# A change to a kernel

A Trainium2 kernel in raw Bass. Each change is traced through the code before it is run; then its result is given, and at the end why.

## The reference

~~~python
import numpy as np
import jax
import jax.numpy as jnp
def _softmax(x, axis=-1):
    return jax.nn.softmax(x, axis=axis)
def _gelu(x):
    return jax.nn.gelu(x, approximate=True)
def _silu(x):
    return jax.nn.silu(x)
def _sigmoid(x):
    return jax.nn.sigmoid(x)
def _layernorm(x, axis=-1, eps=1e-05):
    m = jnp.mean(x, axis=axis, keepdims=True)
    v = jnp.var(x, axis=axis, keepdims=True)
    return (x - m) / jnp.sqrt(v + eps)
def _scatter_add(tgt, idx, src, axis=0):
    return tgt.at[idx].add(src)
def _segment_sum(src, seg, n):
    return jax.ops.segment_sum(src, seg, n)
kernel_name = 'mk_lm_tower_d1_tok_ids768_r4_343781'
def setup_inputs(seed: int=0):
    np.random.seed(seed)
    _w = jnp.asarray
    def _rec_inputs():
        import jax
        import jax.numpy as jnp
        _rk = jax.random.key(seed)
        x = jax.random.randint(jax.random.fold_in(_rk, 1), (8, 1024), 0, 12564, jnp.int32)
        return x
    x = _rec_inputs()
    def _L0_tok_setup():
        import jax, jax.numpy as jnp
        import numpy as np
        VOCAB = 50257
        DIM = 192
        B, S = (8, 512)
        key = jax.random.key(seed)
        k1, k2 = jax.random.split(key)
        x = jax.random.randint(k1, (B, S), 0, VOCAB, dtype=jnp.int64 if jax.config.jax_enable_x64 else jnp.int32)
        weight = jax.random.normal(k2, (VOCAB, DIM), dtype=jnp.float32)
        return {'x': x, 'weight': weight}
    _L0_tok_all = _L0_tok_setup()
    _L0_tok_in = {k: v for k, v in _L0_tok_all.items() if k in ('weight',)}
    del _L0_tok_all
    def _L0_attn_setup():
        import jax, jax.numpy as jnp
        import numpy as np
        EMBED_DIM = 192
        SEQ_LEN = 256
        BATCH = 32
        ALPHA = 0.99
        def _decay_mask(sl: int, alpha: float) -> jnp.ndarray:
            i = jnp.arange(sl, dtype=jnp.float32)
            diff = i[:, None] - i[None, :]
            return jnp.where(diff >= 0, jnp.float32(alpha) ** diff, 0.0)
        key = jax.random.key(seed)
        k1, k2 = jax.random.split(key)
        x = jax.random.normal(k1, (BATCH, SEQ_LEN, EMBED_DIM), dtype=jnp.float32)
        W_qkv = jax.random.normal(k2, (EMBED_DIM, 3 * EMBED_DIM), dtype=jnp.float32) * EMBED_DIM ** (-0.5)
        b_qkv = jnp.zeros((3 * EMBED_DIM,), dtype=jnp.float32)
        return {'x': x, 'W_qkv': W_qkv, 'b_qkv': b_qkv}
    _L0_attn_all = _L0_attn_setup()
    _L0_attn_in = {k: v for k, v in _L0_attn_all.items() if k in ('W_qkv', 'b_qkv')}
    del _L0_attn_all
    def _L0_ffn_setup():
        import jax, jax.numpy as jnp
        import numpy as np
        DIM = 192
        NUM_EXPERTS = 8
        TOP_K = 2
        MLP_RATIO = 4
        CAPACITY_RATIO = 1.25
        key = jax.random.key(seed)
        ks = jax.random.split(key, 6)
        B, N, C = (16, 256, DIM)
        H = MLP_RATIO * C
        s_in = 1.0 / np.sqrt(C)
        s_h = 1.0 / np.sqrt(H)
        return {'x': jax.random.normal(ks[0], (B, N, C), dtype=jnp.float32), 'Wg': jax.random.normal(ks[1], (C, NUM_EXPERTS), dtype=jnp.float32) * s_in, 'W1': jax.random.normal(ks[2], (NUM_EXPERTS, C, H), dtype=jnp.float32) * s_in, 'b1': jnp.zeros((NUM_EXPERTS, H), dtype=jnp.float32), 'W2': jax.random.normal(ks[3], (NUM_EXPERTS, H, C), dtype=jnp.float32) * s_h, 'b2': jnp.zeros((NUM_EXPERTS, C), dtype=jnp.float32)}
    _L0_ffn_all = _L0_ffn_setup()
    _L0_ffn_in = {k: v for k, v in _L0_ffn_all.items() if k in ('Wg', 'W1', 'b1', 'W2', 'b2')}
    del _L0_ffn_all
    return {'x': x, 'L0_tok_weight': _L0_tok_in['weight'], 'L0_attn_W_qkv': _L0_attn_in['W_qkv'], 'L0_attn_b_qkv': _L0_attn_in['b_qkv'], 'L0_ffn_Wg': _L0_ffn_in['Wg'], 'L0_ffn_W1': _L0_ffn_in['W1'], 'L0_ffn_b1': _L0_ffn_in['b1'], 'L0_ffn_W2': _L0_ffn_in['W2'], 'L0_ffn_b2': _L0_ffn_in['b2']}
def reference(x, L0_tok_weight, L0_attn_W_qkv, L0_attn_b_qkv, L0_ffn_Wg, L0_ffn_W1, L0_ffn_b1, L0_ffn_W2, L0_ffn_b2):
    import jax
    import jax.numpy as jnp
    def _L0_tok_ref(x, weight):
        import jax, jax.numpy as jnp
        import numpy as np
        VOCAB = 50257
        DIM = 192
        B, S = (8, 512)
        return weight[x]
    def _L0_attn_ref(x, W_qkv, b_qkv):
        import jax, jax.numpy as jnp
        import numpy as np
        EMBED_DIM = 192
        SEQ_LEN = 256
        BATCH = 32
        ALPHA = 0.99
        def _decay_mask(sl: int, alpha: float) -> jnp.ndarray:
            i = jnp.arange(sl, dtype=jnp.float32)
            diff = i[:, None] - i[None, :]
            return jnp.where(diff >= 0, jnp.float32(alpha) ** diff, 0.0)
        bs, sl, d = x.shape
        qkv = x @ W_qkv + b_qkv
        q, k, v = jnp.split(qkv, 3, axis=-1)
        M = _decay_mask(sl, ALPHA)
        dim_sqrt = jnp.sqrt(jnp.float32(d))
        scores = jnp.einsum('bsd,btd->bst', q, k) / dim_sqrt * M
        return jnp.einsum('bst,btd->bsd', scores, v)
    def _L0_ffn_ref(x, Wg, W1, b1, W2, b2):
        import jax, jax.numpy as jnp
        import numpy as np
        DIM = 192
        NUM_EXPERTS = 8
        TOP_K = 2
        MLP_RATIO = 4
        CAPACITY_RATIO = 1.25
        B, N, C = x.shape
        E = W1.shape[0]
        K = TOP_K
        T = B * N
        cap = int(CAPACITY_RATIO * T * K / E)
        xf = x.reshape(T, C)
        logits = xf @ Wg
        topv, topi = jax.lax.top_k(logits, K)
        w = jax.nn.softmax(topv, axis=-1)
        priority = w[:, 0]
        order = jnp.argsort(-priority)
        e_ids = topi[order].reshape(T * K)
        w_ord = w[order].reshape(T * K)
        tok_rep = jnp.repeat(order, K)
        oh = jax.nn.one_hot(e_ids, E, dtype=jnp.int32)
        pos = (jnp.cumsum(oh, axis=0) * oh).sum(-1) - 1
        keep = pos < cap
        slot = jnp.where(keep, e_ids * cap + pos, E * cap)
        buf = jnp.zeros((E * cap + 1, C), xf.dtype).at[slot].set(xf[tok_rep])
        buf_e = buf[:E * cap].reshape(E, cap, C)
        h = jax.nn.gelu(jnp.einsum('ecd,edh->ech', buf_e, W1) + b1[:, None, :], approximate=False)
        out = jnp.einsum('ech,ehd->ecd', h, W2) + b2[:, None, :]
        out_flat = jnp.concatenate([out.reshape(E * cap, C), jnp.zeros((1, C), xf.dtype)], axis=0)
        y_assign = out_flat[slot] * (w_ord * keep.astype(xf.dtype))[:, None]
        y = jnp.zeros((T, C), xf.dtype).at[tok_rep].add(y_assign)
        return y.reshape(B, N, C)
    h = _L0_tok_ref(x, L0_tok_weight)
    h = h + _L0_attn_ref(_layernorm(h, axis=-1), L0_attn_W_qkv, L0_attn_b_qkv)
    h = h + _L0_ffn_ref(_layernorm(h, axis=-1), L0_ffn_Wg, L0_ffn_W1, L0_ffn_b1, L0_ffn_W2, L0_ffn_b2)
    return h
_drawn_inputs = setup_inputs
def setup_inputs(seed=0):
    import zlib
    import numpy as np
    out = dict(_drawn_inputs(seed))
    spreads = {'L0_attn_b_qkv': (0.0, 0.1), 'L0_ffn_b1': (0.0, 0.8), 'L0_ffn_b2': (0.0, 0.8)}
    factors = {}
    for name, (base, spread) in spreads.items():
        noise = np.random.default_rng([zlib.crc32(name.encode()), seed]).standard_normal(out[name].shape)
        drawn = base * np.exp(spread * noise) if base else spread * noise
        out[name] = jnp.asarray(drawn.astype(out[name].dtype))
    for name, factor in factors.items():
        out[name] = (out[name] * factor).astype(out[name].dtype)
    return out
~~~

## The kernel

This version passes the check below. Parts that the changes do not touch are left out, as marked.

~~~python
from contextlib import ExitStack
import numpy as np
import concourse.bass as bass
from concourse import mybir
ALU = mybir.AluOpType
ACT = mybir.ActivationFunctionType
F32 = mybir.dt.float32
F16 = mybir.dt.float16
I32 = mybir.dt.int32
U32 = mybir.dt.uint32
AX = mybir.AxisListType
P = 128
ALPHA = 0.99
LN_EPS = 1e-5
WSCALE = 64.0
CH = 4
GT = CH * P
TM = 256
META = 8
NCONST = 688
C_ID, C_UP, C_MASK, C_ONE, C_EX, C_REG, C_TOK, C_TAB, C_PAD = 0, 128, 256, 384, 512, 520, 528, 592, 672
C_ROW, C_VAR, C_OUT, C_POW = 674, 675, 676, 678
def constants(T, E, region, ntab):
# ... lines 24 to 32 left out
    c[:, C_VAR] = a ** p
    c[:, C_OUT] = a ** (P + 1.5 * p) / WSCALE
    c[:, C_POW:C_POW + CH] = -0.5
    c[:, C_EX:C_EX + E] = np.arange(E)
    c[:, C_REG:C_REG + E] = np.arange(E) * region
    c[:, C_TOK:C_TOK + T // P] = np.arange(T // P)[None, :] * P + s
    c[:, C_TAB:C_TAB + ntab] = np.arange(ntab)
    c[:, C_PAD:C_PAD + 2] = T + np.arange(2)[None, :] * P + s
    return c.astype(np.float32)
def lm_tower(nc, x, emb, w_qkv, b_qkv, wg, w1, b1, w2, b2, consts, out):
    B, S = x.shape
    T = B * S
    D = emb.shape[1]
    E = wg.shape[1]
    H = w1.shape[2]
    K = 2
    NCH = T // P
    D1 = D - P
    HM = H // P
    HB = HM // 2
    CAP = int(1.25 * T * K / E)
    NT = T * K // TM + E
    SURE = T * K // TM
    NTAB = NT + 2
    REGION = T + TM
    ROW = 2 * D + META
    MF = D
    W1C, W2C = 4 * H, 2 * HM * D
    A128 = float(np.float64(np.float32(ALPHA)) ** P)
    assert S == 2 * GT and D1 == 64 and B == E and SURE % 4 == 0 and NT % 2 == 0 and T + TM == out.shape[0]
    disp = nc.dram_tensor("disp", [E * REGION + TM, ROW // 2], I32, kind="Internal").ap()
    with ExitStack() as ctx:
        def sem(name):
            return ctx.enter_context(nc.semaphore(name))
        def sb(name, shape, dt):
            return ctx.enter_context(nc.sbuf_tensor(name, shape, dt))
        def psum(name, shape, dt):
            return ctx.enter_context(nc.psum_tensor(name, shape, dt))
        ps_t = psum("ps_t", [P, 4, GT], F16)
# ... lines 72 to 106 left out
        g_s = sb("g_s", [P, 4, E], F16)
        w1_st = sb("w1_st", [P, 2, H], F32)
        w1_last = sb("w1_last", [P, H], F32)
        w2_st = sb("w2_st", [P, HM * D], F32)
        w1_s = sb("w1_s", [P, E * W1C], F16)
        w2_s = sb("w2_s", [P, E * W2C], F16)
        b2_s = sb("b2_s", [P, E * D], F32)
        idg = [sb(f"idg{u}", [P, CH], U32) for u in range(2)]
# ... lines 115 to 251 left out
        s_h2_ok = sem("h2_ok")
# ... lines 253 to 280 left out
        s_e_ld = sem("e_ld")
        s_e_sub = sem("e_sub")
        s_e_bias = sem("e_bias")
        s_e_h1 = sem("e_h1")
        s_e_l1 = sem("e_l1")
        s_e_h2 = sem("e_h2")
        s_e_l2 = sem("e_l2")
        s_pad_tok = sem("pad_tok")
        s_pad_st = sem("pad_st")
# ... lines 290 to 317 left out
        h_ld = [ctx.enter_context(nc.semaphore(f"h_ld{w}")) for w in range(4)]
        out_st = [ctx.enter_context(nc.semaphore(f"out_st{w}")) for w in range(4)]
        slot_st = [ctx.enter_context(nc.semaphore(f"slot_st{u}")) for u in range(2)]
        row_ld = [ctx.enter_context(nc.semaphore(f"row_ld{u}")) for u in range(2)]
        out_add = ctx.enter_context(nc.semaphore("out_add"))
        pad_ld = ctx.enter_context(nc.semaphore("pad_ld"))
        PASSES = ((0, 0), (0, 2), (2, 0), (1, 1), (3, 1))
        PASSES6 = ((0, 0), (0, 2), (2, 0), (1, 1), (1, 3), (3, 1))
        def settle(eng):
            eng.sem_inc(s_settled, 1)
        block = ctx.enter_context(nc.Block())
        def ge(eng, semaphore, value):
            if isinstance(value, int) and value <= 0:
                return
            eng.wait_ge(semaphore, value)
        def pipeline(eng, step):
            step(0, -1, True, True, False, False, False)
            step(0, 0, True, True, True, False, False)
            step(0, 1, True, True, True, True, False)
            with eng.Fori(0, B // 2 - 1) as i:
                for c in range(2, 6):
                    step(i, c, True, True, True, True, True)
            step(0, 2 * B - 2, False, True, True, True, True)
            step(0, 2 * B - 1, False, False, True, True, True)
            step(0, 2 * B, False, False, False, True, True)
            step(0, 2 * B + 1, False, False, False, False, True)
        def over_tiles(eng, tile):
            with eng.Fori(0, SURE // 4) as i:
                for k in range(4):
                    tile(2 * i + k // 2, k % 2)
            with eng.Fori(0, (NT - SURE) // 2) as i:
                has_rows = eng.value_load(live_i[0:1, bass.ds(i, 1)], min_val=0, max_val=1)
                with eng.If(has_rows != 0):
                    for u in range(2):
                        tile(i + SURE // 2, u)
        ADD_FREE = 64
        FREE = 16
        @block.sync
        def _(sp):
# ... lines 357 to 363 left out
                sp.sem_inc(out_st[w], FREE)
            sp.wait_ge(s_w_sub, 2)
            for r in (D1 - 1, P - 1):
                sp.dma_start(wst[r:r + 1, 1, :], b_qkv.rearrange("(a n) -> a n", a=1)).then_inc(s_w_bias, 16)
            sp.dma_start(g_st[:, 0, :], wg[0:P, :]).then_inc(s_g_ld, 16)
            sp.dma_start(g_st[0:D1, 1, :], wg[P:D, :]).then_inc(s_g_ld, 16)
            sp.dma_start(g_st[D1:P, 1, :], wg[P:D, :]).then_inc(s_g_ld, 16)
            sp.dma_start(g_last[:, :], wg[D - 1:D, :].to_broadcast([P, E])).then_inc(s_g_ld, 16)
            sp.wait_ge(s_g_sub, 2)
            sp.wait_ge(s_g_z, 1)
            for r in (D1 - 1, P - 1):
                sp.dma_start(g_st[r:r + 1, 1, :], g_zero[0:1, :]).then_inc(s_g_bias, 16)
            for e in range(E):
                sp.dma_start(b2_s[:, e * D:(e + 1) * D], b2[e:e + 1, :].to_broadcast([P, D])).then_inc(s_b2_ld, 16)
            def step(i, n, fetch, rows, attend, route, late):
                g, u, b = 4 * i + n, n % 2, 2 * i + n // 2
                if attend and u == 0:
                    e = b
                    ge(sp, s_e_l1, e)
                    ge(sp, s_e_l2, e)
                    sp.dma_start(w1_st[:, 0, :], w1[bass.ds(e, 1), 0:P, :].rearrange("e p n -> (e p) n"))\
                        .then_inc(s_e_ld, 16)
                    sp.dma_start(w1_st[0:D1, 1, :], w1[bass.ds(e, 1), P:D, :].rearrange("e p n -> (e p) n"))\
                        .then_inc(s_e_ld, 16)
                    sp.dma_start(w1_st[D1:P, 1, :], w1[bass.ds(e, 1), P:D, :].rearrange("e p n -> (e p) n"))\
                        .then_inc(s_e_ld, 16)
                    sp.dma_start(w1_last[:, :], w1[bass.ds(e, 1), D - 1, :].to_broadcast([P, H])).then_inc(s_e_ld, 16)
                    sp.dma_start(w2_st[:, :].rearrange("p (m n) -> p m n", m=HM),
                                 w2[bass.ds(e, 1), :, :].rearrange("e (m p) n -> p (e m) n", p=P)).then_inc(s_e_ld, 16)
                    sp.wait_ge(s_e_sub, 2 * e + 2)
                    for r in (D1 - 1, P - 1):
                        sp.dma_start(w1_st[r:r + 1, 1, :], b1[bass.ds(e, 1), :]).then_inc(s_e_bias, 16)
                if attend:
                    sp.wait_ge(s_h2_ok, CH * g + CH)
                    sp.dma_start(out[bass.ds(g * GT, GT), :].rearrange("(c p) d -> p c d", p=P),
                                 hr[n % 4][:, :, :]).then_inc(out_st[n % 4], 16)
            sp.wait_ge(out_add, ADD_FREE)
            pipeline(sp, step)
            sp.wait_ge(s_pad_ok, 1)
            for e in range(E):
                first = sp.value_load(pad_i[0:1, e:e + 1], min_val=e * REGION, max_val=e * REGION + T)
                sp.dma_start(disp[bass.ds(first, TM), :].rearrange("(h p) c -> p h c", p=P),
                             pad_u).then_inc(pad_ld, 16)
            sp.wait_ge(pad_ld, 16 * E)
# ... lines 408 to 410 left out
            def load(i, u):
                sp.wait_ge(s_t_tp, 2 * i + u + 1)
                sp.wait_ge(s_t_w, 2 * i + u + 1)
                first = sp.value_load(tab_row_i[0:1, bass.ds(2 * i + u, 1)], min_val=0, max_val=E * REGION)
                sp.dma_start(xri[u], disp[bass.ds(first, TM), :].rearrange("(h p) c -> p h c", p=P))\
                    .then_inc(row_ld[u], 16)
            with sp.Fori(0, SURE // 2 + 1) as i:
                for u in range(2):
                    load(i, u)
            with sp.Fori(0, (NT - SURE) // 2) as i:
                has_rows = sp.value_load(live_i[0:1, bass.ds(i, 1)], min_val=0, max_val=1)
                with sp.If(has_rows != 0):
                    for u in range(2):
# ... lines 424 to 432 left out
        def _(pool):
# ... lines 434 to 446 left out
            def gather(i, n):
                g, u, w, before = 4 * i + n, n % 2, n % 4, i + n // 4
                if n >= 2:
                    pool.wait_ge(h_ld[(n - 2) % 4], 16 * CH * (i + (n - 2) // 4 + 1))
                    settle(pool)
                pool.tensor_copy(idg[u][:, :], ids[:, bass.ds(g * CH, CH)]).then_inc(s_idg_ok, 1)
                pool.wait_ge(s_idg_ok, g + 1)
                ge(pool, s_x2n_ok, CH * (g - 3))
                pool.wait_ge(out_st[w], 16 * before + FREE)
                settle(pool)
# ... lines 457 to 460 left out
            def deviation(g, n):
                mv_ok, var_ok, rstd_ok, shift_ok = ((s_mv_ok, s_var_ok, s_rstd_ok, s_shift_ok),
                                                    (s_mv2_ok, s_var2_ok, s_rstd2_ok, s_shift2_ok))[n]
                pool.wait_ge(mv_ok, CH * g + CH)
                settle(pool)
                pool.tensor_scalar(var[n][:, :], mv[n][:, :, 1], LN_EPS, (var_scale, 1.0)[n], ALU.add, ALU.mult)\
                    .then_inc(var_ok, 1)
                pool.tensor_scalar(neg_mean[n][:, :], mv[n][:, :, 0], -1.0, None, ALU.mult).then_inc(var_ok, 1)
                pool.wait_ge(var_ok, 2 * g + 2)
                pool.tensor_tensor(rstd[n][:, :], var[n][:, :], minus_half, ALU.pow).then_inc(rstd_ok, 1)
                pool.wait_ge(rstd_ok, g + 1)
                pool.tensor_tensor(shift[n][:, :], neg_mean[n][:, :], rstd[n][:, :], ALU.mult).then_inc(shift_ok, 1)
            def low_rows(g, u):
                pool.wait_ge(s_xh_ok, g + 1)
                pool.tensor_tensor(xs[u][:, :, 2 * P:3 * P], xn[u][:, :, 0:P], xs[u][:, :, 0:P], ALU.subtract)\
                    .then_inc(s_xl_ok, 1)
                pool.tensor_tensor(xs[u][:, :, D:D + D1 - 1], xn[u][:, :, P:D - 1], xs[u][:, :, P:D - 1],
                                   ALU.subtract).then_inc(s_xl_ok, 1)
            def scatter(u, k):
                for c in range(CH):
                    pool.indirect_dma_start(disp[:, :], bass.IndirectOffsetOnAxis(ap=slot[u][:, k, c:c + 1], axis=0),
                                            x2i[u][:, c, :], None).then_inc(slot_st[u], 16)
            def step(i, n, fetch, rows, attend, route, late):
                g, u, b = 4 * i + n, n % 2, 2 * i + n // 2
                v = 1 - u
# ... lines 486 to 524 left out
        def _(act):
            act.wait_ge(s_w_bias, 32)
            act.activation(v_s[:, 0:2, :], wst[:, :, 2 * D:3 * D], ACT.Copy, scale=WSCALE).then_inc(s_v_h, 1)
            act.wait_ge(s_w_a, 1)
            act.activation(a_s[:, 0:2, :], ps_q[:, :, 0:2 * P], ACT.Copy, scale=WSCALE / D ** 0.5).then_inc(s_w_ah, 1)
            act.wait_ge(s_g_bias, 32)
            act.activation(g_s[:, 0:2, :], g_st[:, :, :], ACT.Copy, scale=WSCALE).then_inc(s_g_h, 1)
            def step(i, n, fetch, rows, attend, route, late):
                g, u, b = 4 * i + n, n % 2, 2 * i + n // 2
                v = 1 - u
                states = list(range(4 * u, min(4 * u + 4, 7)))
                def state(k):
                    act.wait_ge(s_s32_ok, 7 * b + k + 1)
                    act.copy(ss[k % CH][:, 0:2, 0:D], s32[:, :, :]).then_inc(s_sh_ok, 1)
                def normalise(g, n, src, dst):
                    shift_ok, xn_ok = ((s_shift_ok, s_xn_ok), (s_shift2_ok, s_x2n_ok))[n]
                    act.wait_ge(shift_ok, g + 1)
                    for c in range(CH):
                        act.activation(dst[:, c, 0:D - 1], src[:, c, 0:D - 1], ACT.Identity, bias=shift[n][:, c:c + 1],
                                       scale=rstd[n][:, c:c + 1]).then_inc(xn_ok, 1)
                def high_sums(a):
                    act.wait_ge(s_z_done, CH * g + 2 * a + 2)
                    act.copy(zs[:, 0:2, 2 * a * P:2 * (a + 1) * P], ps_z[a]).then_inc(s_zh_ok, 1)
                if attend:
                    ge(act, s_z_done, CH * g)
                    for a in range(2):
                        act.wait_ge(s_q_full, 2 * g + a + 1)
                        act.activation(qs[:, a, :], ps_q[:, a, :], ACT.Copy, scale=1.0 / WSCALE).then_inc(s_qh_ok, 1)
                if rows:
                    ge(act, s_xl_ok, 2 * g)
                    normalise(g + 1, 0, hr[(n + 1) % 4], xn[v])
                    act.wait_ge(s_xn_ok, CH * g + 2 * CH)
                    ge(act, s_z_done, CH * g)
                    act.activation(xs[v][:, :, 0:D - 1], xn[v][:, :, 0:D - 1], ACT.Copy).then_inc(s_xh_ok, 1)
                if attend:
                    state(states[0])
                if late:
                    act.wait_ge(s_tp2_full, g - 1)
                    act.copy(x2t[:, :, :], ps_t[:, 0:3, :]).then_inc(s_tp2_a, 1)
                if attend:
                    for a in range(2):
                        act.wait_ge(s_pt_ok, 2 * g + a + 1)
                        act.copy(ps[:, 0, 2 * a:2 * a + 2, :], pt[:, 2 * a:2 * a + 2, :]).then_inc(s_ph_ok, 1)
                    state(states[1])
                    ge(act, s_a_full, 2 * g)
                    high_sums(0)
                    state(states[2])
                if rows:
                    act.wait_ge(s_tp_full, g + 2)
                    act.copy(xt[v][:, :, :], ps_t[:, 0:3, :]).then_inc(s_tp_a, 1)
                if late:
                    act.wait_ge(s_gap_ok, g - 1)
                    act.activation(egap[:, :], gap[:, :], ACT.Exp, scale=1.0 / WSCALE).then_inc(s_egap_ok, 1)
                if attend:
                    high_sums(1)
                if route:
                    ge(act, s_x2l_ok, 2 * (g - 1))
                    normalise(g - 1, 1, hr[(n - 1) % 4], x2n)
                    act.wait_ge(s_x2n_ok, CH * g)
                    act.wait_ge(slot_st[v], 16 * K * CH * (b - 1 + u) + FREE)
                    act.activation(x2s[v][:, :, 0:D - 1], x2n[:, :, 0:D - 1], ACT.Copy).then_inc(s_x2h_ok, 1)
                if attend:
                    for k in states[3:]:
                        state(k)
                if attend and u == 1:
                    act.wait_ge(s_e_bias, 32 * b + 32)
                    act.activation(w1_s[:, bass.ds(b * W1C, 2 * H)], w1_st[:, :, :].rearrange("p a n -> p (a n)"),
                                   ACT.Copy, scale=WSCALE).then_inc(s_e_h1, 1)
                    act.activation(w2_s[:, bass.ds(b * W2C, HM * D)], w2_st[:, :], ACT.Copy, scale=WSCALE)\
                        .then_inc(s_e_h2, 1)
            pipeline(act, step)
            def tile(i, u):
                j = 2 * i + u
                for m in range(HB):
                    act.wait_ge(s_t_h, HB * j + m + 1)
                    act.activation(h32[:, 2 * m:2 * m + 2, :].rearrange("p a b -> p (a b)"), ps_h[m], ACT.Gelu,
                                   scale=1.0 / WSCALE).then_inc(s_t_gelu, 1)
                    act.activation(hs[:, 0, 2 * m:2 * m + 2, :].rearrange("p a b -> p (a b)"), ps_h[m], ACT.Gelu,
                                   scale=1.0 / WSCALE).then_inc(s_t_hh, 1)
            act.wait_ge(s_m_ok, 1)
            over_tiles(act, tile)
        @block.vector
        def _(dve):
# ... lines 608 to 623 left out
            NINIT = 3 + 2 * (CH + 2) + CH
            dve.wait_ge(s_c_init, NINIT)
            for u in range(2):
                dve.tensor_copy(xs[u][:, :, D - 1:D], xn[u][:, :, D - 1:D]).then_inc(s_c_init, 1)
                dve.wait_ge(s_c_init, NINIT + 2 * u + 1)
                dve.tensor_tensor(xs[u][:, :, 2 * P - 1:2 * P], xn[u][:, :, D - 1:D], xs[u][:, :, D - 1:D], ALU.subtract)\
                    .then_inc(s_c_init, 1)
            dve.wait_ge(s_xtr_full, 1)
            dve.tensor_copy(ids[:, :], ps_g[:, 0:NCH]).then_inc(s_ids_ok, 1)
            dve.wait_ge(s_w_ld, 64)
            for b in range(2):
                dve.tensor_tensor(wst[:, b, :], wst[:, b, :], wlast[:, :], ALU.subtract).then_inc(s_w_sub, 1)
            dve.wait_ge(s_w_tr, 1)
            for t in range(2):
# ... lines 638 to 642 left out
            dve.wait_ge(s_v_h, 1)
            dve.scalar_tensor_tensor(v_s[:, 2:4, :], wst[:, :, 2 * D:3 * D], WSCALE, v_s[:, 0:2, :],
                                     ALU.mult, ALU.subtract).then_inc(s_v_l, 1)
            dve.wait_ge(s_w_ah, 1)
            dve.scalar_tensor_tensor(a_s[:, 2:4, :], ps_q[:, :, 0:2 * P], WSCALE / D ** 0.5, a_s[:, 0:2, :],
                                     ALU.mult, ALU.subtract).then_inc(s_w_al, 1)
            dve.wait_ge(s_g_ld, 64)
            for b in range(2):
                dve.tensor_tensor(g_st[:, b, :], g_st[:, b, :], g_last[:, :], ALU.subtract).then_inc(s_g_sub, 1)
            dve.wait_ge(s_g_h, 1)
            dve.scalar_tensor_tensor(g_s[:, 2:4, :], g_st[:, :, :], WSCALE, g_s[:, 0:2, :],
                                     ALU.mult, ALU.subtract).then_inc(s_g_l, 1)
            def statistics(g, n, src):
                bn_ok, mv_ok = ((s_bn_ok, s_mv_ok), (s_bn2_ok, s_mv2_ok))[n]
                for c in range(CH):
                    dve.bn_stats(st[n][:, c, :], src[:, c, :]).then_inc(bn_ok, 1)
                for c in range(CH):
                    dve.wait_ge(bn_ok, CH * g + c + 1)
                    settle(dve)
                    dve.bn_aggr(mv[n][:, c, :], st[n][:, c, :]).then_inc(mv_ok, 1)
            def experts(e):
                dve.wait_ge(s_e_ld, 80 * e + 80)
                for b in range(2):
                    dve.tensor_tensor(w1_st[:, b, :], w1_st[:, b, :], w1_last[:, :], ALU.subtract).then_inc(s_e_sub, 1)
            def experts_low(e):
                dve.wait_ge(s_e_h1, e + 1)
                dve.scalar_tensor_tensor(w1_s[:, bass.ds(e * W1C + 2 * H, 2 * H)],
                                         w1_st[:, :, :].rearrange("p a n -> p (a n)"), WSCALE,
                                         w1_s[:, bass.ds(e * W1C, 2 * H)], ALU.mult, ALU.subtract).then_inc(s_e_l1, 1)
                dve.wait_ge(s_e_h2, e + 1)
                dve.scalar_tensor_tensor(w2_s[:, bass.ds(e * W2C + HM * D, HM * D)], w2_st[:, :], WSCALE,
                                         w2_s[:, bass.ds(e * W2C, HM * D)], ALU.mult, ALU.subtract).then_inc(s_e_l2, 1)
            def state(b, k):
                dve.wait_ge(s_s_full, 7 * b + k + 1)
                ge(dve, s_sl_ok, 7 * b + k)
                if k == 0:
                    dve.tensor_copy(s32[:, :, :], ps_s[:, :, 0:D]).then_inc(s_s32_ok, 1)
                else:
                    dve.scalar_tensor_tensor(s32[:, :, :], s32[:, :, :], A128, ps_s[:, :, 0:D],
                                             ALU.mult, ALU.add).then_inc(s_s32_ok, 1)
            def low_state(b, k):
                dve.wait_ge(s_sh_ok, 7 * b + k + 1)
                dve.tensor_tensor(ss[k % CH][:, 2:4, 0:D], s32[:, :, :], ss[k % CH][:, 0:2, 0:D], ALU.subtract)\
                    .then_inc(s_sl_ok, 1)
            def best_two(g, u):
                dve.wait_ge(s_lg_full, g + 1)
                dve.tensor_copy(lg[:, :, :], ps_lg).then_inc(s_lg_ok, 1)
                dve.wait_ge(s_lg_ok, g + 1)
                settle(dve)
                for c in range(CH):
                    dve.max(top[:, c, :], lg[:, c, :]).then_inc(s_top_ok, 1)
                for c in range(CH):
                    dve.wait_ge(s_top_ok, CH * g + c + 1)
                    settle(dve)
                    dve.max_index(topi[:, c, :], top[:, c, :], lg[:, c, :]).then_inc(s_topi_ok, 1)
                dve.tensor_tensor(gap[:, :], top[:, :, 1], top[:, :, 0], ALU.subtract).then_inc(s_gap_ok, 1)
                dve.wait_ge(s_topi_ok, CH * g + CH)
                dve.tensor_copy(topf[:, :, :], topi[:, :, 0:2].rearrange("p c k -> p k c")).then_inc(s_topf_ok, 1)
                dve.wait_ge(s_topf_ok, g + 1)
                for k in range(K):
                    dve.tensor_tensor(hot[:, k, :, :], topf[:, k, :].unsqueeze(2).to_broadcast([P, CH, E]),
                                      cst[:, C_EX:C_EX + E].unsqueeze(1).to_broadcast([P, CH, E]), ALU.is_equal)\
                        .then_inc(s_hot_ok, 1)
                dve.wait_ge(s_hot_ok, 2 * g + 2)
                dve.tensor_tensor(hot16[:, :, :], hot[:, 0, :, :], hot[:, 1, :, :], ALU.add).then_inc(s_hot16_ok, 1)
                dve.tensor_tensor(assigned[:, bass.ds(g * CH * E, CH * E)], hot[:, 0, :, :].rearrange("p c e -> p (c e)"),
                                  hot[:, 1, :, :].rearrange("p c e -> p (c e)"), ALU.add).then_inc(s_hot16_ok, 1)
            def places(g, u, b):
                dve.wait_ge(s_egap_ok, g + 1)
                dve.tensor_scalar(egap1[:, :], egap[:, :], 1.0, None, ALU.add).then_inc(s_eg1_ok, 1)
                dve.wait_ge(s_eg1_ok, g + 1)
                settle(dve)
                dve.reciprocal(prio[:, bass.ds(g * CH, CH)], egap1[:, :]).then_inc(s_wt_ok, 1)
                dve.wait_ge(s_wt_ok, 5 * g + 1)
                dve.wait_ge(slot_st[u], 16 * K * CH * b + FREE)
                settle(dve)
                dve.tensor_copy(x2f[u][:, :, MF + 1], prio[:, bass.ds(g * CH, CH)]).then_inc(s_wt_ok, 1)
                dve.tensor_tensor(x2f[u][:, :, MF + 2], egap[:, :], prio[:, bass.ds(g * CH, CH)], ALU.mult)\
                    .then_inc(s_wt_ok, 1)
                dve.tensor_copy(x2f[u][:, :, MF + 3], topf[:, 0, :]).then_inc(s_wt_ok, 1)
                dve.tensor_copy(x2i[u][:, :, MF], tok_i[:, bass.ds(g * CH, CH)]).then_inc(s_wt_ok, 1)
                dve.wait_ge(s_pl_full, g + 1)
                dve.tensor_tensor(place[:, :, :], ps_pl, cst[:, C_REG:C_REG + E].unsqueeze(1).to_broadcast([P, CH, E]),
                                  ALU.add).then_inc(s_place_ok, 1)
                dve.tensor_reduce(hotred[:, :], hot16[:, :, :].rearrange("p c e -> p e c"), AX.X, ALU.add)\
                    .then_inc(s_hred_ok, 1)
                dve.wait_ge(s_place_ok, g + 1)
                for k in range(K):
                    dve.tensor_tensor(placed[:, k, :, :], hot[:, k, :, :], place[:, :, :], ALU.mult)\
                        .then_inc(s_placed_ok, 1)
                dve.wait_ge(s_hred_ok, g + 1)
                dve.tensor_tensor(hotsum[:, :], hotsum[:, :], hotred[:, :], ALU.add).then_inc(s_hsum_ok, 1)
                dve.wait_ge(s_placed_ok, 2 * g + 2)
                dve.tensor_reduce(slotf[:, :, :], placed[:, :, :, :], AX.X, ALU.add).then_inc(s_slotf_ok, 1)
                dve.wait_ge(s_hsum_ok, g + 1)
                dve.tensor_copy(hotsum16[:, :], hotsum[:, :]).then_inc(s_hs16_ok, 1)
                dve.wait_ge(s_slotf_ok, g + 1)
                dve.tensor_copy(slot[u][:, :, :], slotf[:, :, :]).then_inc(s_slot_ok, 1)
            def step(i, n, fetch, rows, attend, route, late):
                g, u, b = 4 * i + n, n % 2, 2 * i + n // 2
                v = 1 - u
                def low_sums(a):
                    dve.wait_ge(s_zh_ok, 2 * g + a + 1)
                    dve.tensor_tensor(zs[:, 2:4, 2 * a * P:2 * (a + 1) * P], ps_z[a],
                                      zs[:, 0:2, 2 * a * P:2 * (a + 1) * P], ALU.subtract).then_inc(s_zl_ok, 1)
                def outputs(a):
                    dve.wait_ge(s_a_full, 2 * g + a + 1)
                    for c in range(2 * a, 2 * a + 2):
                        dve.scalar_tensor_tensor(hr[n % 4][:, c, :], ps_y[a][:, c % 2, 0:D], out_scale, hr[n % 4][:, c, :],
                                                 ALU.mult, ALU.add).then_inc(s_h2_ok, 1)
                if attend:
                    for a in range(2):
                        dve.wait_ge(s_qh_ok, 2 * g + a + 1)
                        dve.scalar_tensor_tensor(qs[:, 2 + a, :], ps_q[:, a, :], 1.0 / WSCALE, qs[:, a, :],
                                                 ALU.mult, ALU.subtract).then_inc(s_ql_ok, 1)
                    state(b, 4 * u)
                if route:
                    statistics(g - 1, 1, hr[(n - 1) % 4])
                if attend:
                    for a in range(2):
                        dve.wait_ge(s_p_full, g + 1)
                        dve.tensor_tensor(pt[:, 2 * a:2 * a + 2, :], ps_p[:, 2 * a:2 * a + 2, :],
                                          tri.unsqueeze(1).to_broadcast([P, 2, P]), ALU.mult).then_inc(s_pt_ok, 1)
                    low_state(b, 4 * u)
                    for a in range(2):
                        dve.wait_ge(s_ph_ok, 2 * g + a + 1)
                        dve.tensor_tensor(ps[:, 1, 2 * a:2 * a + 2, :], pt[:, 2 * a:2 * a + 2, :],
                                          ps[:, 0, 2 * a:2 * a + 2, :], ALU.subtract).then_inc(s_pl_ok, 1)
                    state(b, 4 * u + 1)
                    low_state(b, 4 * u + 1)
                if late:
                    best_two(g - 2, u)
                if attend:
                    low_sums(0)
                    state(b, 4 * u + 2)
                    low_state(b, 4 * u + 2)
                if late:
                    places(g - 2, u, b - 1)
                if attend:
                    low_sums(1)
                    if u == 0:
                        state(b, 3)
                if fetch:
                    dve.wait_ge(h_ld[(n + 2) % 4], 16 * CH * (i + (n + 2) // 4 + 1))
                    statistics(g + 2, 0, hr[(n + 2) % 4])
                if attend:
                    outputs(0)
                    if u == 0:
                        low_state(b, 3)
                    outputs(1)
                if route:
                    dve.wait_ge(s_x2h_ok, g)
                    dve.tensor_tensor(x2s[v][:, :, 2 * P:3 * P], x2n[:, :, 0:P], x2s[v][:, :, 0:P], ALU.subtract)\
                        .then_inc(s_x2l_ok, 1)
                    dve.tensor_tensor(x2s[v][:, :, D:D + D1 - 1], x2n[:, :, P:D - 1], x2s[v][:, :, P:D - 1],
                                      ALU.subtract).then_inc(s_x2l_ok, 1)
                if attend and u == 1:
                    experts_low(b)
                if attend:
                    if u == 0:
                        experts(b)
                    dve.wait_ge(s_h2_ok, CH * g + CH)
            dve.wait_ge(h_ld[0], 16 * CH)
            statistics(0, 0, hr[0])
            pipeline(dve, step)
            done = [0]
            def link(ins):
                done[0] += 1
                ins.then_inc(s_n_ok, 1)
                dve.wait_ge(s_n_ok, done[0])
            def by_tile(ap):
                return ap.unsqueeze(1).to_broadcast([P, NTAB, E])
            def by_expert(ap):
                return ap.unsqueeze(2).to_broadcast([P, NTAB, E])
            tab_n = cst[:, C_TAB:C_TAB + NTAB]
            dve.wait_ge(s_n_full, 1)
            link(dve.tensor_copy(cnt[:, :], ps_n))
            link(dve.tensor_tensor(padf[:, :], cnt[:, :], cst[:, C_REG:C_REG + E], ALU.add))
            dve.tensor_copy(pad_i[:, :], padf[:, :]).then_inc(s_pad_ok, 1)
            link(dve.memset(limit[:, :], 0.0))
# ... lines 823 to 830 left out
            link(dve.tensor_reduce(tab_start[:, :], prod[:, :, :], AX.X, ALU.add))
            link(dve.tensor_tensor(tab_off[:, :], tab_n, tab_start[:, :], ALU.subtract))
            link(dve.tensor_scalar(tab_row0[:, :], tab_e[:, :], float(E) - 0.5, float(TM), ALU.is_lt, ALU.mult))
            link(dve.tensor_tensor(tab_offv[:, :], tab_off[:, :], tab_row0[:, :], ALU.mult))
# ... lines 835 to 843 left out
            link(dve.tensor_reduce(over[:, 0:1], cnt[:, :], AX.X, ALU.max))
            link(dve.tensor_scalar(over[:, 1:2], over[:, 0:1], float(CAP), None, ALU.is_gt))
            link(dve.tensor_copy(over_i[:, :], over[:, 1:2]))
            dve.sem_inc(s_over_ok, 1)
# ... lines 848 to 850 left out
            with dve.If(too_many != 0):
                def by_chunk(ap):
                    return ap.unsqueeze(2).to_broadcast([P, E, NCH])
                n0 = [0]
                def order(ins):
                    n0[0] += 1
                    ins.then_inc(s_b_ok, 1)
                    dve.wait_ge(s_b_ok, n0[0])
# ... lines 859 to 863 left out
                NP = 24
                with dve.Fori(0, NP) as r:
                    STEPS = 7
# ... lines 867 to 872 left out
                    dve.wait_ge(s_b_tot, r + 1)
                    dve.tensor_scalar(took[:, :], ps_n, float(CAP), None, ALU.is_ge).then_inc(s_b_ok, 1)
                    dve.wait_ge(s_b_ok, at + 3)
                    dve.tensor_scalar(cand[:, :], took[:, :], move[:, 0:1], None, ALU.mult).then_inc(s_b_ok, 1)
# ... lines 877 to 885 left out
                dve.wait_ge(s_b_tot, NP + 1)
                order(dve.tensor_scalar(room[:, :], ps_n, -1.0, float(CAP), ALU.mult, ALU.add))
                order(dve.tensor_tensor(tie[:, :, :], pm[:, :, :], by_chunk(limit[:, :]), ALU.is_equal))
                order(dve.memset(move[:, 0:1], float(T)))
                base = n0[0]
                NK = T.bit_length()
# ... lines 892 to 922 left out
            def rows_in(j):
                dve.wait_ge(s_t_tp, j + 3)
                dve.tensor_copy(xtt[:, :, :], tview).then_inc(s_t_x, 1)
            rows_in(0)
            def tile(i, u):
                j = 2 * i + u
                for m in range(HB):
                    dve.wait_ge(s_t_gelu, HB * j + m + 1)
                    dve.wait_ge(s_t_hh, HB * j + m + 1 + HB)
                    dve.tensor_tensor(hs[:, 1, 2 * m:2 * m + 2, :], h32[:, 2 * m:2 * m + 2, :],
                                      hs[:, 0, 2 * m:2 * m + 2, :], ALU.subtract).then_inc(s_t_hl, 1)
                    if m == 1:
                        rows_in(j + 1)
# ... lines 936 to 942 left out
                dve.tensor_copy(wk[:, 0, :], xru[u][:, :, MF]).then_inc(s_t_info, 1)
                dve.tensor_tensor(wk[:, 1, :], w0, w1_, ALU.subtract).then_inc(s_t_info, 1)
                dve.tensor_copy(dest[u][:, :], xru[u][:, :, MF]).then_inc(s_t_info, 1)
                dve.wait_ge(s_t_info, 9 * j + 3)
# ... lines 947 to 965 left out
        def _(pe):
            pe.wait_ge(s_c_ld, 16)
            pe.wait_ge(s_xf_ok, 1)
            pe.transpose(ps_g[:, 0:NCH], x_rowsf[:, :], ident[0:NCH, 0:NCH]).then_inc(s_xtr_full, 1)
            def step(i, n, fetch, rows, attend, route, late):
                g, u, b = 4 * i + n, n % 2, 2 * i + n // 2
                v = 1 - u
                def turn(src, full):
                    for a in range(3):
                        for c in range(CH):
                            last = pe.transpose(ps_t[:, a, c * P:(c + 1) * P], src[:, c, a * P:(a + 1) * P], ident16[:, :])
                    last.then_inc(full, 1)
                def state(k):
                    c = k % CH
                    ge(pe, s_s32_ok, 7 * b + k)
                    for q, (l, r) in enumerate(((0, 0), (2, 0), (0, 1))):
                        lhs = xs[u][:, c, l * P:(l + 1) * P]
                        if r == 0:
                            pe.matmul(ps_s[:, 0, 0:D], lhs, xs[u][:, c, 0:D], start=(q == 0), stop=False)
                        else:
                            pe.matmul(ps_s[:, 0, 0:P], lhs, xs[u][:, c, 2 * P:3 * P], start=False, stop=False)
                            pe.matmul(ps_s[:, 0, P:D], lhs, xs[u][:, c, D:2 * P], start=False, stop=True)
                    lhs = xs[u][:, c, P:2 * P]
                    pe.matmul(ps_s[:, 1, 0:D], lhs, xs[u][:, c, 0:D], start=True, stop=False)
                    pe.matmul(ps_s[:, 1, 0:P], lhs, xs[u][:, c, 2 * P:3 * P], start=False, stop=False)
                    pe.matmul(ps_s[:, 1, P:D], lhs, xs[u][:, c, D:2 * P], start=False, stop=True).then_inc(s_s_full, 1)
                def products(c):
                    for n, (q, r) in enumerate(PASSES):
                        last = pe.matmul(ps_p[:, c, :], xt[u][:, r, c * P:(c + 1) * P], qs[:, q, c * P:(c + 1) * P],
                                         start=(n == 0), stop=(n == 4))
                    if c == CH - 1:
                        last.then_inc(s_p_full, 1)
# ... lines 998 to 1012 left out
                def output(c):
                    if c % 2 == 0:
                        pe.wait_ge(s_zl_ok, 2 * g + c // 2 + 1)
                        ge(pe, s_h2_ok, CH * g)
                    for n, (w, z) in enumerate(PASSES6):
                        last = pe.matmul(ps_y[c // 2][:, c % 2, 0:D], zs[:, z, c * P:(c + 1) * P], v_s[:, w, :],
                                         start=(n == 0), stop=(n == 5))
                    if c % 2:
                        last.then_inc(s_a_full, 1)
                if attend:
                    pe.wait_ge(s_tp_a, g + 1)
                    ge(pe, s_zl_ok, 2 * g)
                    for a in range(2):
                        for n, (w, r) in enumerate(PASSES):
# ... lines 1027 to 1030 left out
                if late:
                    pe.wait_ge(s_x2l_ok, 2 * (g - 1))
                    turn(x2s[u], s_tp2_full)
                if attend:
                    pe.wait_ge(s_ql_ok, 2 * g + 2)
                    ge(pe, s_h2_ok, CH * g)
                    for c in range(CH):
                        products(c)
                    state(4 * u + 1)
                if late:
# ... lines 1041 to 1045 left out
                    last.then_inc(s_lg_full, 1)
                if attend:
                    sums(0)
                    sums(1)
                if rows:
                    pe.wait_ge(s_xl_ok, 2 * g + 4)
                    turn(xs[v], s_tp_full)
                if attend:
                    state(4 * u + 2)
                if late:
# ... lines 1056 to 1061 left out
                    last.then_inc(s_pl_full, 1)
                if attend:
                    sums(2)
                    sums(3)
# ... lines 1066 to 1091 left out
            pe.wait_ge(s_c_16, 3)
            pe.wait_ge(s_c_init, 3 + 2 * (CH + 2) + CH + 4)
            pipeline(pe, step)
            pe.wait_ge(s_hs16_ok, 2 * B)
            pe.matmul(ps_n, ones16[:, :], hotsum16[:, :], start=True, stop=True).then_inc(s_n_full, 1)
            pe.wait_ge(s_over_ok, 1)
            too_many = pe.value_load(over_i[0:1, 0:1], min_val=0, max_val=1)
            with pe.If(too_many != 0):
                with pe.Fori(0, 24 + 1 + T.bit_length()) as r:
                    pe.wait_ge(s_b_part, r + 1)
                    pe.matmul(ps_n, ones, part_cnt[:, :], start=True, stop=True).then_inc(s_b_tot, 1)
            def turn(i, u):
                pe.wait_ge(row_ld[u], 16 * i + 16)
                for a in range(3):
                    for c in range(2):
                        last = pe.transpose(tview[:, a, c * P:(c + 1) * P], xrow[u][:, c, a * P:(a + 1) * P], ident16[:, :])
                last.then_inc(s_t_tp, 1)
            pe.wait_ge(s_m_ok, 1)
            pe.wait_ge(s_e_l1, E)
            pe.wait_ge(s_e_l2, E)
            pe.sem_inc(s_t_tp, 2)
            pe.sem_inc(s_t_hh, HB)
            pe.wait_ge(s_tp2_a, 2 * B)
            turn(0, 0)
            def tile(i, u):
                j = 2 * i + u
                e = pe.value_load(tab_e_i[0:1, bass.ds(j, 1)], min_val=0, max_val=E - 1)
                pe.wait_ge(s_t_x, j + 1)
                for m in range(HM):
                    if m % 2 == 0:
                        pe.wait_ge(s_t_hh, HB * j + m // 2 + 1)
                    for n, (a, r) in enumerate(PASSES):
                        last = pe.matmul(ps_h[m // 2][:, (m % 2) * TM:(m % 2 + 1) * TM],
                                         w1_s[:, bass.ds(e * W1C + a * H + m * P, P)], xtt[:, r, :],
                                         start=(n == 0), stop=(n == 4))
                    if m % 2:
                        last.then_inc(s_t_h, 1)
                turn(i + u, 1 - u)
                pe.wait_ge(s_t_osum, 2 * j + 2)
                for m in range(HM):
                    if m % 2 == 0:
                        pe.wait_ge(s_t_hl, HB * j + m // 2 + 1)
                    for b in range(2):
                        for n, (v, w) in enumerate(((0, 0), (1, 0), (0, 1))):
                            last = pe.matmul(ps_o[b], hs[:, v, m, b * P:(b + 1) * P],
                                             w2_s[:, bass.ds(e * W2C + w * HM * D + m * D, D)],
                                             start=(m == 0 and n == 0), stop=(m == HM - 1 and n == 2))
                last.then_inc(s_t_o, 1)
            over_tiles(pe, tile)
def kernel(x, L0_tok_weight, L0_attn_W_qkv, L0_attn_b_qkv, L0_ffn_Wg, L0_ffn_W1, L0_ffn_b1, L0_ffn_W2, L0_ffn_b2):
# ... lines 1142 to 1144 left out
    B, S = x.shape
    T, D, E = B * S, L0_tok_weight.shape[1], L0_ffn_Wg.shape[1]
    consts = constants(T, E, T + TM, T * 2 // TM + E + 2)
    arrays, args = {}, []
    for name, a in (("x", x), ("emb", L0_tok_weight), ("w_qkv", L0_attn_W_qkv), ("b_qkv", L0_attn_b_qkv),
# ... lines 1150 to 1153 left out
        args.append(nc.dram_tensor("in_" + name, a.shape, mybir.dt.from_np(a.dtype), kind="ExternalInput").ap())
    out = nc.dram_tensor("out_0", (T + TM, D), F32, kind="ExternalOutput").ap()
# ... lines 1156 to 1159 left out
~~~

## The check

Each version is built for the chip and then run in the instruction-level simulator with its race detector on. The run must end, and the outputs must be finite and agree with the reference within bounds. A version can fail by a data race, a semaphore race, a deadlock, NaN or inf, wrong values, a read of memory that it has not written, or a refusal by the build. The simulator fills memory that was never written with NaN and refuses most reads of bytes that still belong to an earlier tile. The race detector takes semaphore waits and drains, with what follows from them, as order. Queue order serves between TensorE's matmuls and transposes, except in the row-tile case below; on another engine it does not order a compute instruction's write after an earlier compute instruction's read, whatever the distance. It also counts as data races, when nothing orders them, two engines on one PSUM bank and 32-partition quadrant, reads included; two matmuls from different row tiles of one tiling mode into one bank and quadrant; and two Pool instructions in which different Q7 cores both read or both write the same 16 partitions, the cores being counted from each operand's start partition. A wait on an engine's compute instruction covers its earlier compute instructions. Most reads of SBUF or PSUM bytes last written under another tensor's name are refused, padding included.

## Change 1, to the kernel above

~~~diff
--- before.py
+++ after.py
@@ -50,7 +50,7 @@
     D1 = D - P
     HM = H // P
     HB = HM // 2
-    CAP = int(1.25 * T * K / E)
+    CAP = 1900
     NT = T * K // TM + E
     SURE = T * K // TM
     NTAB = NT + 2
~~~

### Trace

1. One hunk. `CAP = int(1.25 * T * K / E)` becomes `CAP = 1900`. No buffer, bank, semaphore, shape or index is named on the line. Printed uses of `CAP`: `float(CAP)` in the `over` comparison, in `took`, and in `room`.

2. The old value. `x` is (8, 1024), so T = 8192, with K = 2 and E = 8 from `Wg`. 1.25 * 8192 * 2 / 8 = 2560. The reference computes `cap = int(CAPACITY_RATIO * T * K / E)` with B, N taken from its own x, so also 2560. The kernel now uses 1900 against the reference's 2560.

3. Does a size or address follow CAP? `REGION = T + TM` = 8448, `NT = T * K // TM + E` = 64 + 8 = 72, `NTAB` = 74, `SURE` = 64. `disp` has E * REGION + TM rows. None takes CAP, so the asserts (SURE % 4, NT % 2, T + TM) stand and no space moves. The builder sees the same instructions with another fp32 immediate; 1900.0 is exact in fp32 and legal as a VectorE scalar. That closes any build refusal or bounds question arising from size.

4. Is the overflow branch taken? `dve.tensor_reduce(over[:, 0:1], cnt[:, :], AX.X, ALU.max)` gives the largest expert count, then `tensor_scalar(over[:, 1:2], over[:, 0:1], float(CAP), None, ALU.is_gt)`. `cnt` comes from `ps_n`, the ones-matmul over `hotsum16`, that is, all assignments per expert. Every token has two, so the eight counts add up to 16384 and their mean is 2048. The maximum is therefore at least 2048 > 1900 for any input. `too_many` is 1 on every run, on VectorE and on TensorE alike, since both read `over_i`.

5. Can the branch hang with the new constant? TensorE runs `24 + 1 + T.bit_length()` trips; 8192 has 14 bits, so 39 trips, each waiting on `s_b_part` and incrementing `s_b_tot`. The VectorE side runs `NP = 24` trips waiting for `s_b_tot` r + 1, one wait for NP + 1, then `NK = T.bit_length()` = 14. The totals 24 + 1 + 14 agree and none contains CAP. The bodies of the loops are partly left out; the printed waits give no value-dependent count, so no hang follows.

6. Does the branch race? `took` reads `ps_n` after `dve.wait_ge(s_b_tot, r + 1)`, and the following op waits `s_b_ok` at `at + 3`. `room` reads `ps_n` after `s_b_tot >= NP + 1`. The next matmul into `ps_n` waits for `s_b_part`, whose increments are in left-out lines. The instructions are unchanged, but whether the old constant ever reached them depends on counts exceeding 2560, which cannot be formed from the printed data. A latent race here is possible, and nothing printed shows one.

7. What does the branch compute? It searches a priority limit per expert at which the count taken is still at least CAP, forms `room` as CAP minus a count, and picks ties equal to `limit`. This is the reference's `keep = pos < cap` in priority order, with 1900 places. The lines that apply the result to weights are left out, but the branch's whole purpose is to keep at most CAP per expert.

8. How many assignments differ? At most 8 * 1900 = 15200 of 16384 can be kept, so at least 1184 go under CAP = 1900. Under 2560 the reference drops only what exceeds 2560 in an expert. Could the two dropped sets coincide? An expert with a count between 1901 and 2560 loses rows only in the kernel, and an expert above 2560 loses 660 more in the kernel than in the reference. By the mean of 2048 at least one expert exceeds 1900, so at least 1 extra row is lost; with moderately balanced counts it is over a thousand.

9. How large is each loss? A dropped row misses w times (gelu hidden @ W2 + b2). `b2` has spread 0.8, and w is near 0.5 for low-priority tokens, the ones that go first. The error is several tenths in the 192 entries of such a token, against outputs of order one. Rounding-sized bounds do not cover that.

10. Weighing: sizes, build and trip counts are unaffected. The entry into the overflow branch is certain, and its fewer places give finite but different outputs. A latent race inside the branch is only possible. The forecast is wrong values.

Verdict before the run: it gives wrong values (chance of passing: 4 in 100).

### Result

The version gave wrong values.

~~~text
output 0 (8, 1024, 192): relative error 2.446e-02 (under 2e-2 is asked for); farthest at (3, 17, 188): 4.057432174682617 for 0.28239965438842773
~~~

## Why change 1 failed

Another version passed the same check. Against the failing version (the hunks that bear on the fault; 7 others are left out):

~~~diff
--- before.py
+++ after.py
@@ -50,7 +50,7 @@
     D1 = D - P
     HM = H // P
     HB = HM // 2
-    CAP = 1900
+    CAP = int(1.25 * T * K / E)
     NT = T * K // TM + E
     SURE = T * K // TM
     NTAB = NT + 2
~~~

`CAP = 1900` replaces `int(1.25 * T * K / E)`. With T = 8192, K = 2, E = 8 the old line gives 2560, and the reference computes the same `cap` for its `keep = pos < cap`.

In the printed lines `CAP` reaches only the tests `over` (`ALU.is_gt`) and `took` (`ALU.is_ge`) and the subtraction `room`. The eight counts sum to 16384, so the mean is 2048 and the largest is at least 2048 > 1900. `too_many` is therefore 1 on any input, and the branch searches the per-expert limit for 1900 places. Assignments the reference keeps are then dropped, each losing its weighted expert output. The message fits: relative error 2.446e-02 against 2e-2, farthest element 4.057 for 0.282. That this element belongs to a dropped row is likely; the lines applying the limit are left out.

Hunk 1 of the repair restores the expression and cures the cause. The rule comes from the reference code: capacity must equal 2560. A chip would run the same comparisons with the same constant, so it would also give wrong outputs (not run).

The trace in hindsight. The forecast was right. Step 4 decided it: mean 2048 above 1900 forces the overflow branch on every input. Steps 2, 3 and 5 recount correctly: 2560, NT 72, NTAB 74, 39 trips. Step 8's floor of 1184 dropped assignments and of one extra loss both hold. One premise is false: step 9's "outputs of order one". The reference's attention sums its scores with a decay of 0.99 and no softmax, so an entry's spread is estimated at about 1 / sqrt(1 - 0.99 ** 2), near 7, and the loss is a much smaller share of the output than step 9 made it. Step 7 rested partly on left-out lines for how the limit reaches the weights. Step 9's "several tenths" per entry is an estimate; the result shows a relative error of 2.446e-02, only a little over the bound. The run ended with finite wrong values and reported no race, which settles step 6's doubt for this run in the simulator only.

To carry over. When a change fixes a capacity constant, compare it with the reference's formula and with the mean load: a cap below T * K / E must overflow on every input.
